# A change to a kernel

A Trainium2 kernel in raw Bass. Each change is traced through the code before it is run; then its result is given, and at the end why.

## The inputs

From the reference program:

~~~python
kernel_name = 'mk_audio_tower_d1_tok_audfeat1024_r4_a05583'
~~~

The reference program's inputs, by name, type and shape:

~~~text
x: float32 [64, 125, 128]
L0_tok_W: float32 [256, 256]
L0_tok_b: float32 [256]
L0_tok_gamma: float32 [256]
L0_tok_beta: float32 [256]
L0_attn_Wq: float32 [256, 256]
L0_attn_Wk: float32 [256, 256]
L0_attn_Wv: float32 [256, 256]
L0_attn_Wo: float32 [256, 256]
L0_ffn_router_w: float32 [256, 4]
L0_ffn_router_b: float32 [4]
L0_ffn_w1: float32 [4, 256, 1024]
L0_ffn_w3: float32 [4, 256, 1024]
L0_ffn_w2: float32 [4, 1024, 256]
~~~

## The kernel

This version passes the check below. Parts that the changes do not touch are left out, as marked.

~~~python
from contextlib import ExitStack
import concourse.bass as bass
from concourse import mybir
F32 = mybir.dt.float32
F32R = mybir.dt.float32r
I32 = mybir.dt.int32
U32 = mybir.dt.uint32
ALU = mybir.AluOpType
ACT = mybir.ActivationFunctionType
AX = mybir.AxisListType
CLIPS, SEQ, HEADS, HD = 64, 64, 16, 16
DM = HEADS * HD
TOKENS = CLIPS * SEQ
TILE = 128
PAIRS = TOKENS // (2 * TILE)
EXPERTS, FF = 4, 1024
KC = DM // 128
# ... lines 18 to 25 left out
C = {}
# ... lines 27 to 30 left out
    C[_name] = (_at, _at + _width)
# ... lines 32 to 59 left out
def wait(eng, sem, value):
    if not isinstance(value, int) or value > 0:
        eng.wait_ge(sem, value)
# ... lines 63 to 74 left out
class Shared:
    def __init__(self, nc, ctx):
        def sb(name, shape, dt=F32):
            return ctx.enter_context(nc.sbuf_tensor(name, shape, dt))
# ... lines 79 to 98 left out
def attention_phase(nc, patches, w_tok, vecs, w_qkv, w_o, w_r, consts, w13, w2, out, rows, shared):
    with ExitStack() as ctx:
        def sb(name, shape, dt=F32):
            return ctx.enter_context(nc.sbuf_tensor(name, shape, dt))
        def sem(name):
            return ctx.enter_context(nc.semaphore(name))
# ... lines 105 to 111 stand in the diff
        def k(name):
            return K[:, C[name][0]:C[name][1]]
        pt = sb("pt", [128, 2, KC, 128])
# ... lines 115 to 121 left out
        mv2 = sb("mv2", [128, 2, 2])
        sd2 = sb("sd2", [128, 2])
        rs2 = sb("rs2", [128, 2])
# ... lines 125 to 148 stand in the diff
        sd3 = sb("sd3", [128, 2])
        rs3 = sb("rs3", [128, 2])
        xrow = [sb(f"xrow{s}", [128, 2, ROW]) for s in range(2)]
        xnT = sb("xnT", [128, 2, KC, 128])
# ... lines 153 to 156 left out
        rk = sb("rk", [128, 2, 4])
        mask = [sb(f"mask{s}", [128, 2, 4]) for s in range(2)]
# ... lines 159 to 191 left out
        tabf = sb("tabf", [128, 2 * BLOCKS])
        padrow = sb("padrow", [1, EXPERTS], I32)
        chosen = shared.chosen
# ... lines 195 to 206 stand in the diff
        S["scat_hi"], S["scat_lo"] = shared.scat_hi, shared.scat_lo
        block = ctx.enter_context(nc.Block())
        @block.sync
        def _(sp):
            for dst, src, ready in ((K[:, :], consts, "embed_in"), (wtok[:, :, :], w_tok, "embed_in"),
                                    (vec[:, :, :], vecs[:, 0:3 * DM].rearrange("p (a n) -> p a n", a=3), "embed_in"),
                                    (rbias[:, :], vecs[:, 3 * DM:3 * DM + 4], "const_in"), (wqkv[:, :, :], w_qkv, "const_in"),
                                    (wo[:, :, :], w_o, "const_in"), (wr[:, :, :], w_r, "const_in")):
                if ready == "const_in" and src is w_qkv:
                    sp.dma_start(pt[:, :, :, :], patches[0]).then_inc(S["pt_in"], 16)
                sp.dma_start(dst, src).then_inc(S[ready], 16)
            def write_padding():
                sp.wait_ge(S["pad_ready"], 1)
                sp.wait_ge(S["padrow_ready"], 1)
                for e in range(EXPERTS):
                    end = sp.value_load(padrow[0:1, e:e + 1], min_val=e * REGION, max_val=e * REGION + TOKENS - 2 * TILE)
                    for at, tiles in ((0, 4), (BLOCK, 2)):
# ... lines 224 to 227 left out
            def step(i, par, front, att, back, route):
# ... lines 229 to 233 left out
                if back:
                    wait(sp, S["x2_ready"], i)
                    sp.dma_start(out[bass.ds((i - 1) * 256, 256), :].rearrange("(u p) n -> p u n", p=128),
                                 x2[:, :, :]).then_inc(S["out_stored"], 16)
                if att:
                    wait(sp, S["h_ready"], i + 1)
                    sp.dma_start(held[:, :, :], h[par][:, :, :]).then_inc(S["held_in"], 16)
# ... lines 241 to 245 left out
            sp.wait_ge(S["out_stored"], 16 * PAIRS)
        @block.tensor
        def _(pe):
            pe.wait_ge(S["embed_in"], 16 * 3)
            def distances(a, u):
                if u == 1:
                    wait(pe, S["dist_ready"], 4 * a + 2)
                for j in range(8):
                    mm = pe.matmul(DB[j // 4][:, (j % 4) * 128:(j % 4 + 1) * 128], tk[:, u, j, :],
                                   tq[:, u, j, :, :].rearrange("p g q -> p (g q)"), start=True, stop=True)
                mm.then_inc(S["d_done"], 1)
# ... lines 257 to 273 stand in the diff
                    wait(pe, S["pt_in"], 16 * (f + 1))
                    wait(pe, S["tka_ready"], 2 * f - 1)
                    for u in range(2):
                        for c in range(KC):
                            mm = pe.matmul(M0[:, u * DM:(u + 1) * DM], pt[:, u, c, :], wtok[:, c, :],
                                           start=(c == 0), stop=(c == KC - 1))
                    mm.then_inc(S["e_done"], 1)
                if att or back:
                    wait(pe, S["tka_ready"], 2 * (i + 1) if att else 2 * PAIRS)
                    wait(pe, S["tkb_ready"], 2 * (i + 1) if att else 2 * PAIRS)
                if back:
                    wait(pe, S["v_ready"], 4 * i)
# ... lines 286 to 293 stand in the diff
                                           v[1 - par][:, u, j, :, :, :].rearrange("p a b c -> p (a b c)"),
                                           start=True, stop=True)
                        mm.then_inc(S["av_done"], 1)
# ... lines 297 to 304 stand in the diff
                    wait(pe, S["an_ready"], 8 * i)
                    for u in range(2):
                        for c in range(2):
                            mm = pe.transpose(M1[:, (2 * u + c) * 128:(2 * u + c + 1) * 128],
                                              an[:, u, c, :, :].rearrange("p a b -> p (a b)"), k("ident"))
                    mm.then_inc(S["at_done"], 1)
                if att:
# ... lines 312 to 321 stand in the diff
                if front:
                    wait(pe, S["hn_ready"], 2 * f + 2)
                    for u in range(2):
                        for c in range(KC):
                            mm = pe.transpose(M3[:, (2 * u + c) * 128:(2 * u + c + 1) * 128],
                                              hn[:, u, c * 128:(c + 1) * 128], k("ident"))
                    mm.then_inc(S["ht_done"], 1)
                if att:
                    densities(a, 1, 1)
                    densities(a, 1, 0)
                if front:
# ... lines 333 to 342 stand in the diff
                        wait(pe, S["den_ready"], 4 * a + 4)
                    for u in range(2):
                        for c in range(KC):
                            mm = pe.transpose(P1[:, (2 * u + c) * 128:(2 * u + c + 1) * 128],
# ... lines 347 to 353 stand in the diff
                        for c in range(KC):
                            mm = pe.matmul(P1[:, u * 4:u * 4 + 4], xnT[:, u, c, :], wr[:, c, :],
                                           start=(c == 0), stop=(c == KC - 1))
# ... lines 357 to 363 stand in the diff
                        for m in range(8):
                            mm = pe.transpose(PS[:, 2 * u + m // 4, (m % 4) * 128:(m % 4 + 1) * 128],
                                              aug[:, u, 1, 2 * m:2 * m + 2, :, :].rearrange("p a b c -> p (a b c)"),
                                              k("ident"))
                        mm.then_inc(S["tk_done"], 1)
                        if att:
                            wait(pe, S["dist_ready"], 4 * a + 3 + u)
                        for m in range(8):
                            mm = pe.matmul(DB[u][:, m * 64:(m + 1) * 64],
                                           aug[:, u, 0, 2 * m:2 * m + 2, :, :].rearrange("p a b c -> p (a b c)"),
                                           k("fold"), start=True, stop=True)
# ... lines 375 to 387 stand in the diff
                    pe.matmul(P1[:, 24:32], k("ones"), msk, start=True, stop=True).then_inc(S["px_done"], 1)
            walk(pe, step)
        @block.vector
        def _(dve):
            dve.memset(aug[:, :, :, :, :, :], 0.0).then_inc(S["zero_ready"], 1)
# ... lines 393 to 400 stand in the diff
                    dve.memset(aug[own, u, 0, :, c, HD + 1:HD + 2], 1.0)
                    dve.memset(aug[own, u, 1, :, c, HD:HD + 1], 1.0)
                    for s in range(2):
                        last = dve.memset(v[s][own, u, :, c, :, HD:VW], 1.0)
                last.then_inc(S["init_ready"], 1)
            dve.wait_ge(S["embed_in"], 16 * 3)
            dve.tensor_copy(base[:, :], k("region")).then_inc(S["init_ready"], 1)
            dve.tensor_copy(tokno[:, :], k("number")).then_inc(S["init_ready"], 1)
            def stats(src, st, mv, p, n1, n2, ready, upto):
                dve.wait_ge(ready, upto)
                for u in range(2):
                    last = dve.bn_stats(st[:, u, :], src(u)).then_inc(S[n1], 1)
                wait_apart(dve, S["passed_dve"], S[n1], 2 * p + 2)
                for u in range(2):
                    last = dve.bn_aggr(mv[:, u, :], st[:, u, :]).then_inc(S[n2], 1)
            def inverse(sd, rs, p, n1, n2):
                dve.wait_ge(S[n1], p + 1)
                dve.reciprocal(rs[:, :], sd[:, :]).then_inc(S[n2], 1)
                dve.wait_ge(S[n2], p + 1)
            def densities(a, u):
                for half in (1, 0):
                    dve.wait_ge(S["p_done"], 4 * a + 2 * u + 2 - half)
# ... lines 423 to 430 left out
            def probabilities(a, u):
                dve.wait_ge(S["e_ready"], 2 * a + u + 1)
                if u == 0:
                    wait(dve, S["av_done"], 2 * a)
                dve.tensor_tensor(prob[:, u, :], dist[:, u, :], den[:, u, :], ALU.mult).then_inc(S["w_ready"], 1)
            def normalise(b, u):
                dve.wait_ge(S["av_done"], 2 * b + u + 1)
                for g in range(2):
                    own = slice(64 * g, 64 * g + 64)
                    den_ps = PS[own, 1 + 2 * u:3 + 2 * u, 0:16 * VW].rearrange(
                        "p k (j c d e) -> p k j c d e", j=4, c=2, d=2)[:, :, :, :, g, HD]
                    dve.reciprocal(rden[own, u, :, :, :], den_ps).then_inc(S["rden_ready"], 1)
                if u == 0:
                    wait(dve, S["at_done"], b)
                for g in range(2):
                    own = slice(64 * g, 64 * g + 64)
                    dve.wait_ge(S["rden_ready"], 4 * b + 2 * u + g + 1)
                    for q in range(2):
                        o_ps = PS[own, 1 + 2 * u + q, 0:16 * VW].rearrange(
                            "p (j c d e) -> p j c d e", j=4, c=2, d=2)[:, :, :, g, 0:HD]
                        dst = an[own, u, :, 4 * q:4 * q + 4, :].rearrange("p c j e -> p j c e")
                        dve.tensor_tensor(dst, o_ps, rden[own, u, q, :, :].unsqueeze(3).to_broadcast([64, 4, 2, HD]),
                                          ALU.mult).then_inc(S["an_ready"], 1)
            def gates(c, par):
                g0 = 5 * c
                dve.wait_ge(S["ex_ready"], c + 1)
                dve.tensor_tensor(mg[:, :, :], ex[:, :, :], mask[par][:, :, :], ALU.mult).then_inc(S["gate_step"], 1)
# ... lines 458 to 462 left out
                dve.tensor_tensor(xrow[par][:, :, DM:DM + 4], mg[:, :, :],
                                  r2[:, :].unsqueeze(2).to_broadcast([128, 2, 4]), ALU.mult).then_inc(S["gate_step"], 1)
                dve.tensor_copy(xrow[par][:, :, DM + 4:DM + 5], tokno[:, :].unsqueeze(2)).then_inc(S["gate_step"], 1)
# ... lines 466 to 468 left out
            def step(i, par, front, att, back, route):
                f, a, b = i + 1, i, i - 1
                if front:
                    dve.wait_ge(S["e_done"], f + 1)
                    wait(dve, S["yn_ready"], 2 * f)
                    dve.tensor_tensor(y[:, :, :], M0[:, :].rearrange("p (u n) -> p u n", u=2),
                                      vec[:, 0:1, :].to_broadcast([128, 2, DM]), ALU.add).then_inc(S["y_ready"], 1)
                    stats(lambda u: y[:, u, :], st1, mv1, f, "st1_ready", "mv1_ready", S["y_ready"], f + 1)
                if isinstance(i, int) and i < 0:
# ... lines 478 to 483 stand in the diff
                if front:
                    inverse(sd1, rs1, f, "sd1_ready", "rs1_ready")
                    wait(dve, S["yg_ready"], f)
# ... lines 487 to 492 stand in the diff
                    stats(lambda u: h[1 - par][:, u, :], st2, mv2, f, "st2_ready", "mv2_ready", S["h_ready"], f + 1)
                if att:
                    densities(a, 0)
                if front:
                    inverse(sd2, rs2, f, "sd2_ready", "rs2_ready")
                    wait(dve, S["ht_done"], f)
                    for u in range(2):
                        dve.tensor_scalar(hn[:, u, :], h[1 - par][:, u, :], mv2[:, u, 0:1], rs2[:, u:u + 1],
                                          ALU.subtract, ALU.mult).then_inc(S["hn_ready"], 1)
                if back:
                    dve.wait_ge(S["wo_done"], i)
                    wait(dve, S["out_stored"], 16 * (i - 1))
                    dve.wait_ge(S["held_in"], 16 * i)
# ... lines 506 to 511 stand in the diff
                    inverse(sd3, rs3, b, "sd3_ready", "rs3_ready")
                    wait(dve, S["scat_hi"], 32 * (i - 2))
                    wait(dve, S["scat_lo"], 32 * (i - 2))
                    for u in range(2):
                        dve.tensor_scalar(xrow[1 - par][:, u, 0:DM], x2[:, u, :], mv3[:, u, 0:1], rs3[:, u:u + 1],
                                          ALU.subtract, ALU.mult).then_inc(S["xn_ready"], 1)
                if att:
                    densities(a, 1)
                    add_density(a, 1)
                if front:
                    for u in range(2):
                        dve.wait_ge(S["v_done"], 2 * f + u + 1)
                        for c in range(2):
                            own = slice(64 * c, 64 * c + 64)
                            dve.tensor_copy(v[1 - par][own, u, :, c, :, 0:HD],
                                            PS[own, 2 * u + 1, 0:DM].rearrange("p (j g e) -> p j g e", j=8, g=2))\
                               .then_inc(S["v_ready"], 1)
                        dve.wait_ge(S["sq_ready"], 2 * f + u + 1)
                        if u == 0:
                            wait(dve, S["xy_done"], f)
                        dve.tensor_reduce(nrm[:, u, :, :].rearrange("p a b -> p (a b)"),
                                          sq[:, u, :].rearrange("p (a e) -> p a e", e=HD), AX.X, ALU.add)\
                           .then_inc(S["nrm_ready"], 1)
                        dve.wait_ge(S["nrm_ready"], 2 * f + u + 1)
                        dve.tensor_scalar(nrm[:, u, 0, :], nrm[:, u, 0, :], 0.25, None, ALU.mult).then_inc(S["nq_ready"], 1)
                        dve.wait_ge(S["nq_ready"], 2 * f + u + 1)
                        nq = nrm[:, u, 0, :].unsqueeze(2).to_broadcast([128, HEADS, 2])
                        nk = nrm[:, u, 1, :].unsqueeze(2).to_broadcast([128, HEADS, 2])
                        clip = k("clip").unsqueeze(1).to_broadcast([128, HEADS, 2])
# ... lines 541 to 550 stand in the diff
                                      rbias[:, :].unsqueeze(1).to_broadcast([128, 2, 4]), ALU.add).then_inc(S["lg_ready"], 1)
                    dve.wait_ge(S["lg_ready"], i)
                    g0 = 4 * b
                    for u in range(2):
                        other = lg[:, u, :].unsqueeze(1).to_broadcast([128, 4, 4])
                        this = lg[:, u, :].unsqueeze(2).to_broadcast([128, 4, 4])
                        dve.tensor_tensor(gt[:, u, :, :], other, this, ALU.is_gt).then_inc(S["gt_ready"], 1)
                        dve.tensor_tensor(ge[:, u, :, :], other, this, ALU.is_ge).then_inc(S["ge_ready"], 1)
                    dve.tensor_reduce(m1[:, :, 0], lg[:, :, :], AX.X, ALU.max).then_inc(S["rk_ready"], 1)
                    dve.wait_ge(S["gt_ready"], 4 * b + 2)
                    dve.wait_ge(S["ge_ready"], 4 * b + 2)
                    dve.tensor_tensor(gt[:, :, :, :].rearrange("p u i j -> p u (i j)"),
                                      gt[:, :, :, :].rearrange("p u i j -> p u (i j)"),
                                      k("after").unsqueeze(1).to_broadcast([128, 2, 16]), ALU.mult).then_inc(S["gt_ready"], 1)
                    dve.tensor_tensor(ge[:, :, :, :].rearrange("p u i j -> p u (i j)"),
                                      ge[:, :, :, :].rearrange("p u i j -> p u (i j)"),
                                      k("before").unsqueeze(1).to_broadcast([128, 2, 16]), ALU.mult).then_inc(S["ge_ready"], 1)
                    dve.wait_ge(S["gt_ready"], 4 * b + 3)
                    dve.wait_ge(S["ge_ready"], 4 * b + 3)
                    dve.tensor_tensor(gt[:, :, :, :], gt[:, :, :, :], ge[:, :, :, :], ALU.add).then_inc(S["gt_ready"], 1)
                    dve.wait_ge(S["rk_ready"], 2 * b + 1)
                    wait(dve, S["ex_ready"], b)
                    dve.tensor_tensor(lm[:, :, :], lg[:, :, :], m1[:, :, :].to_broadcast([128, 2, 4]), ALU.subtract)\
                       .then_inc(S["lm_ready"], 1)
                    dve.wait_ge(S["gt_ready"], 4 * b + 4)
                    dve.tensor_reduce(rk[:, :, :].rearrange("p u e -> p (u e)"),
                                      gt[:, :, :, :].rearrange("p u i j -> p (u i) j"), AX.X, ALU.add)\
# ... lines 578 to 584 stand in the diff
                    probabilities(a, 0)
                if front:
                    dve.wait_ge(S["tk_done"], 2 * f + 1)
                    if att:
                        dve.wait_ge(S["d_done"], 2 * a + 2)
                    dve.tensor_copy(tk[:, 0, 4:8, :], M1[:, :].rearrange("p (m n) -> p m n", m=4))\
                       .then_inc(S["tkb_ready"], 1)
                if front:
                    dve.wait_ge(S["tk_done"], 2 * f + 2)
                    dve.tensor_copy(tk[:, 1, 4:8, :], M3[:, :].rearrange("p (m n) -> p m n", m=4))\
                       .then_inc(S["tkb_ready"], 1)
# ... lines 596 to 607 stand in the diff
            n = [0]
            def link(ins):
                n[0] += 1
                ins.then_inc(S["tab_step"], 1)
                dve.wait_ge(S["tab_step"], n[0])
            dve.wait_ge(S["slot_step"], 14 * (PAIRS - 1) + 4)
            link(dve.tensor_tensor(cnt[:, :], base[:, :], k("region"), ALU.subtract))
            link(dve.tensor_tensor(cmpb[:, :, :], cnt[:, :].unsqueeze(2).to_broadcast([128, 4, 9]),
                                   k("steps").unsqueeze(1).to_broadcast([128, 4, 9]), ALU.is_gt))
# ... lines 617 to 620 left out
            link(dve.tensor_tensor(past[:, :, :], k("blockno").unsqueeze(1).to_broadcast([128, 4, BLOCKS]),
                                   cum[:, :].unsqueeze(2).to_broadcast([128, 4, BLOCKS]), ALU.is_ge))
            link(dve.tensor_tensor(be[:, :], past[:, 0, :], past[:, 1, :], ALU.add))
            link(dve.tensor_tensor(be[:, :], be[:, :], past[:, 2, :], ALU.add))
            link(dve.tensor_tensor(bs[:, :, :], past[:, 0:3, :], nb[:, 0:3].unsqueeze(2).to_broadcast([128, 3, BLOCKS]),
                                   ALU.mult))
            link(dve.tensor_tensor(bt1[:, :], k("blockno"), bs[:, 0, :], ALU.subtract))
            link(dve.tensor_tensor(bt1[:, :], bt1[:, :], bs[:, 1, :], ALU.subtract))
            link(dve.tensor_tensor(bt1[:, :], bt1[:, :], bs[:, 2, :], ALU.subtract))
            link(dve.tensor_scalar(bt1[:, :], bt1[:, :], float(BLOCK), None, ALU.mult))
            link(dve.tensor_scalar(bt2[:, :], be[:, :], float(REGION), None, ALU.mult))
            link(dve.tensor_tensor(brow[:, :], bt1[:, :], bt2[:, :], ALU.add))
            link(dve.tensor_scalar(bt1[:, :], brow[:, :], -1.0, float(EXPERTS * REGION), ALU.mult, ALU.add))
            link(dve.tensor_tensor(bt2[:, :], bt1[:, :], past[:, 3, :], ALU.mult))
# ... lines 635 to 637 left out
            link(dve.tensor_scalar(chosen[:, :, 0], past[:, 0, :], -1.0, 1.0, ALU.mult, ALU.add))
            for e in (1, 2):
                link(dve.tensor_tensor(chosen[:, :, e], past[:, e - 1, :], past[:, e, :], ALU.subtract))
            link(dve.tensor_copy(chosen[:, :, 3], past[:, 2, :]))
# ... lines 642 to 648 stand in the diff
                act.activation(sd[:, :], mv[:, :, 1], ACT.Sqrt, bias=k(eps)).then_inc(S[n2], 1)
            def distances(a, u):
                act.wait_ge(S["d_done"], 2 * a + u + 1)
# ... lines 652 to 660 left out
            def split(f, u):
                act.wait_ge(S["qk_done"], 2 * f + u + 1)
                wait(act, S["nrm_ready"], 2 * f + u - 1 if u else 2 * f)
                act.activation(sq[:, u, :], PS[:, 2 * u, :], ACT.Square).then_inc(S["sq_ready"], 1)
                if u == 0:
                    wait(act, S["tq_done"], 2 * f)
                for c in range(2):
                    own = slice(64 * c, 64 * c + 64)
                    act.activation(aug[own, u, :, :, c, 0:HD],
                                   PS[own, 2 * u, :].rearrange("p (a h e) -> p a h e", a=2, h=HEADS), ACT.Copy)\
                       .then_inc(S["data_ready"], 1)
# ... lines 672 to 676 left out
            def factors(f, a, u, att):
                act.wait_ge(S["tk_done"], 2 * f + u + 1)
                if att and u == 0:
                    act.wait_ge(S["d_done"], 2 * a + 2)
                act.activation(tk[:, u, 0:4, :].rearrange("p a b -> p (a b)"), PS[:, 2 * u, :], ACT.Copy)\
                   .then_inc(S["tka_ready"], 1)
                act.wait_ge(S["tq_done"], 2 * f + u + 1)
                for g in range(2):
                    own = slice(64 * g, 64 * g + 64)
                    act.activation(tq[own, u, :, g, :], DB[u][own, :].rearrange("p (m q) -> p m q", m=8),
                                   ACT.Copy).then_inc(S["tq_ready"], 1)
            def step(i, par, front, att, back, route):
                f, a, b = i + 1, i, i - 1
                if front:
                    deviation(mv1, sd1, f, "eps_tok", "mv1_ready", "sd1_ready", "rs1_ready")
                if att:
                    distances(a, 0)
                if back:
# ... lines 695 to 708 stand in the diff
                if back:
                    deviation(mv3, sd3, b, "eps_ln", "mv3_ready", "sd3_ready", "rs3_ready")
                if att:
                    roots(a, 0)
                if front:
                    split(f, 0)
                if back:
                    act.wait_ge(S["xnt_done"], i)
                    wait(act, S["lg_done"], b)
                    act.activation(xnT[:, :, :, :].rearrange("p a b c -> p (a b c)"), P1[:, :], ACT.Copy)\
                       .then_inc(S["xnT_ready"], 1)
                if att:
                    roots(a, 1)
                act.preload_act_table_set("natural_log_exp_and_others")
                if front:
# ... lines 724 to 730 left out
                if back:
                    act.wait_ge(S["lm_ready"], i)
                    wait(act, S["gate_step"], 5 * b)
                    act.activation(ex[:, :, :], lm[:, :, :], ACT.Exp).then_inc(S["ex_ready"], 1)
                if front:
                    factors(f, a, 1, att)
                if back:
                    act.wait_ge(S["px_done"], i)
                    wait(act, S["slot_ready"], 2 * b)
                    act.activation(px[:, :, :, :].rearrange("p a b c -> p (a b c)"), P1[:, 16:32], ACT.Copy)\
# ... lines 741 to 743 left out
        def _(pool):
# ... lines 745 to 749 left out
            pool.tensor_copy(pad[:, :, DM + 4:DM + 5], k("dump").unsqueeze(2)).then_inc(S["pad_ready"], 1)
            def step(i, par, front, att, back, route):
                f, a, b = i + 1, i, i - 1
                if route:
# ... lines 754 to 760 stand in the diff
                    link(1, pool.tensor_tensor(slot[:, 0, :], px[:, 0, 0, :], base[:, :], ALU.add))
                    link(2, pool.tensor_tensor(mid[:, :], px[:, 1, 0, :], base[:, :], ALU.add))
                    link(3, pool.tensor_tensor(slot[:, 1, :], px[:, 0, 1, :], mid[:, :], ALU.add))
                    link(4, pool.tensor_tensor(base[:, :], px[:, 1, 1, :], mid[:, :], ALU.add))
                    if isinstance(c, int) and c == PAIRS - 2:
                        pool.tensor_copy(padrow[:, :], base[0:1, :]).then_inc(S["padrow_ready"], 1)
                        pool.wait_ge(S["padrow_ready"], 1)
                    link(5, pool.tensor_tensor(slot[:, :, :], slot[:, :, :], mask[par][:, :, :], ALU.mult))
                    link(6, pool.tensor_tensor(t2[:, :, 0:1], mask[par][:, :, 0:1], mask[par][:, :, 1:2], ALU.add))
                    link(7, pool.tensor_tensor(t2[:, :, 1:2], t2[:, :, 0:1], mask[par][:, :, 2:3], ALU.add))
                    link(8, pool.tensor_tensor(t3[:, :, 0:1], slot[:, :, 1:2], mask[par][:, :, 0:1], ALU.mult))
                    link(9, pool.tensor_tensor(t3[:, :, 1:3], slot[:, :, 2:4], t2[:, :, :], ALU.mult))
# ... lines 773 to 782 left out
                if front:
# ... lines 784 to 788 left out
                    if back:
                        pool.wait_ge(S["held_in"], 16 * i)
                    pool.tensor_tensor(h[1 - par][:, :, :], yg[:, :, :], vec[:, 2:3, :].to_broadcast([128, 2, DM]),
                                       ALU.add).then_inc(S["h_ready"], 1)
                if route:
                    if isinstance(c, int) and c == PAIRS - 1:
                        pool.wait_ge(S["pad_out"], 16 * (2 * EXPERTS + 1))
                    wait_apart(pool, S["passed_pool"], S["gate_step"], 5 * c + 5)
                    for u in range(2):
                        for ix, done in ((ihi, "scat_hi"), (ilo, "scat_lo")):
                            pool.indirect_dma_start(rows[:, :], bass.IndirectOffsetOnAxis(ap=ix[:, u, :], axis=0),
                                                    xrow[par][:, u, :], None).then_inc(S[done], 16)
                if att:
                    for u in range(2):
                        pool.wait_ge(S["ra_ready"], 2 * a + u + 1)
# ... lines 804 to 809 stand in the diff
        def sb(name, shape, dt=F32):
            return ctx.enter_context(nc.sbuf_tensor(name, shape, dt))
        def sem(name):
            return ctx.enter_context(nc.semaphore(name))
# ... lines 814 to 820 left out
        wah = sb("wah", [128, FCH, 2, KC, 128], F32R)
        wal = sb("wal", [128, FCH, 2, KC, 128], F32R)
        wbh = sb("wbh", [128, FCH, DM], F32R)
        wbl = sb("wbl", [128, FCH, DM], F32R)
        xh = [sb(f"xh{s}", [128, KC, BLOCK], F32R) for s in range(2)]
# ... lines 826 to 831 left out
        PS = ctx.enter_context(nc.psum_tensor("PB", [128, 8, 512], F32))
        names = """ident_in gsel_ready gsum_ready gate_ready tok_ready t_done xh_ready xl_ready wah_ready wal_ready wbh_ready
            wbl_ready h1_done h3_done act1_ready hid_ready hh_ready hl_ready o_done oy_act oy_dve added passed_pool""".split()
        S = {n: sem(n) for n in names}
# ... lines 836 to 849 left out
        def _(sp):
            sp.dma_start(ident[:, :], consts[:, 0:128]).then_inc(S["ident_in"], 16)
            sp.wait_ge(shared.scat_hi, 32 * PAIRS)
            sp.wait_ge(shared.scat_lo, 32 * PAIRS)
# ... lines 854 to 893 left out
        def _(pe):
            pe.wait_ge(S["ident_in"], 16)
            def transpose_x(i):
                pe.wait_ge(S["x_in"], 16 * (i + 1))
                wait(pe, S["xh_ready"], KC * i)
                wait(pe, S["xl_ready"], KC * i)
                for c in range(KC):
                    for r in range(4):
                        mm = pe.transpose(PS[:, T + c, r * 128:(r + 1) * 128], xg[:, r, c * 128:(c + 1) * 128],
                                          ident[:, :])
                mm.then_inc(S["t_done"], 1)
            def hidden(i, par, c):
# ... lines 906 to 908 left out
                pe.wait_ge(S["xh_ready"], KC * (i + 1))
                pe.wait_ge(S["xl_ready"], KC * (i + 1))
                for w, (bank, used, done) in enumerate(((H1, "act1_ready", "h1_done"), (H3, "hid_ready", "h3_done"))):
                    wait(pe, S[used], n - 1)
                    for m in range(KC):
                        for t, (a, b) in enumerate(((wah, xh[par]), (wah, xl[par]), (wal, xh[par]))):
                            mm = pe.matmul(PS[:, bank + c % 2, :], a[:, c, w, m, :], b[:, m, :],
                                           start=(m == 0 and t == 0), stop=(m == KC - 1 and t == 2))
                    mm.then_inc(S[done], 1)
            def output(i, c):
# ... lines 919 to 926 left out
                for r in range(4):
                    for t, (a, b) in enumerate(((hh, wbh), (hh, wbl), (hl, wbh))):
                        mm = pe.matmul(PS[:, O + r // 2, (r % 2) * DM:(r % 2 + 1) * DM],
# ... lines 930 to 932 left out
                mm.then_inc(S["o_done"], 1)
# ... lines 934 to 946 left out
        def high(act, src, dst, ready):
            act.activation(dst, src, ACT.Copy).then_inc(S[ready], 1)
        def low(dve, src, hi, dst, ready):
            dve.tensor_tensor(dst, src, hi.bitcast(F32), ALU.subtract).then_inc(S[ready], 1)
        @block.scalar
        def _(act):
# ... lines 953 to 973 left out
            def body(i, par, first, last):
                for c in range(FCH):
# ... lines 976 to 978 left out
                    act.activation(act1[:, c % 2, :], PS[:, H1 + c % 2, :], ACT.Silu).then_inc(S["act1_ready"], 1)
# ... lines 980 to 1003 left out
        def _(dve):
# ... lines 1005 to 1014 left out
            def split_x(i, par):
                wait(dve, S["h3_done"], FCH * (i - 1))
                for c in range(KC):
                    dve.wait_ge(S["xh_ready"], KC * i + c + 1)
                    low(dve, PS[:, T + c, :], xh[par][:, c, :], xl[par][:, c, :], "xl_ready")
            def rows_out(i):
# ... lines 1021 to 1023 left out
                for r in range(2, 4):
                    dve.tensor_scalar(oy[:, r, :], PS[:, O + 1, (r - 2) * DM:(r - 1) * DM], gate[:, r:r + 1], None,
                                      ALU.mult).then_inc(S["oy_dve"], 1)
# ... lines 1027 to 1084 left out
def layout(x, L0_tok_W, L0_tok_b, L0_tok_gamma, L0_tok_beta, L0_attn_Wq, L0_attn_Wk, L0_attn_Wv, L0_attn_Wo,
# ... lines 1086 to 1093 left out
    wo = L0_attn_Wo.T.reshape(8, 2, HD, DM).transpose(0, 2, 1, 3).reshape(128, 2, DM)
# ... lines 1095 to 1120 left out
~~~

## The check

Each version is built for the chip and then run in the instruction-level simulator with its race detector on. The run must end, and the outputs must be finite and agree with the reference within bounds. A version can fail by a data race, a semaphore race, a deadlock, NaN or inf, wrong values, a read of memory that it has not written, or a refusal by the build. The simulator fills memory that was never written with NaN and refuses most reads of bytes that still belong to an earlier tile.

## Change 1, to the kernel above

~~~diff
--- before.py
+++ after.py
@@ -105,7 +105,11 @@
         K = sb("K", [128, NCONST])
         wtok = sb("wtok", [128, KC, DM])
         wqkv = sb("wqkv", [128, KC, 3 * DM])
+        wqkvh = sb("wqkvh", [128, KC, 3 * DM], F32R)
+        wqkvl = sb("wqkvl", [128, KC, 3 * DM], F32R)
         wo = sb("wo", [128, 2, DM])
+        woh = sb("woh", [128, 2, DM], F32R)
+        wol = sb("wol", [128, 2, DM], F32R)
         wr = sb("wr", [128, KC, EXPERTS])
         vec = sb("vec", [128, 3, DM])
         rbias = sb("rbias", [128, EXPERTS])
@@ -125,24 +129,29 @@
         h = [sb(f"h{s}", [128, 2, DM]) for s in range(2)]
         held = sb("held", [128, 2, DM])
         hn = sb("hn", [128, 2, DM])
-        hnT = sb("hnT", [128, 2, KC, 128])
+        hnTh = sb("hnTh", [128, 2, KC, 128], F32R)
+        hnTl = sb("hnTl", [128, 2, KC, 128], F32R)
         sq = sb("sq", [128, 2, 2 * DM])
         nrm = sb("nrm", [128, 2, 2, HEADS])
         aug = sb("aug", [128, 2, 2, HEADS, 2, R])
-        xb = sb("xb", [128, 2, 2, 2, HEADS])
-        yb = sb("yb", [128, 2, 2, HEADS])
+        xb = sb("xb", [128, 2, 2, 2, 2, HEADS])
+        yb = sb("yb", [128, 2, 2, 2, 2, HEADS])
         v = [sb(f"v{s}", [128, 2, 8, 2, 2, VW]) for s in range(2)]
         tk = sb("tk", [128, 2, 8, 128])
         tq = sb("tq", [128, 2, 8, 2, 64])
-        xT = sb("xT", [64, 2, 128])
-        ybd = sb("ybd", [64, HEADS * 64])
+        xs = sb("xs", [128, 2, 128], F32R)
+        yh = sb("yh", [128, 64], F32R)
+        yl = sb("yl", [128, 64], F32R)
+        ybdh = sb("ybdh", [128, HEADS, 64], F32R)
+        ybdl = sb("ybdl", [128, HEADS, 64], F32R)
         dist = sb("dist", [128, 2, 1024])
         den = sb("den", [128, 2, 1024])
         dsum = sb("dsum", [128, 2, 1024])
         prob = sb("prob", [128, 2, 1024])
         rden = sb("rden", [128, 2, 2, 4, 2])
         an = sb("an", [128, 2, 2, 8, HD])
-        at = sb("at", [128, 2, 2, 2, 64])
+        ath = sb("ath", [128, 2, 2, 2, 64], F32R)
+        atl = sb("atl", [128, 2, 2, 2, 64], F32R)
         x2 = sb("x2", [128, 2, DM])
         st3 = sb("st3", [128, 2, 6])
         mv3 = sb("mv3", [128, 2, 2])
@@ -195,12 +204,14 @@
         PS = ctx.enter_context(nc.psum_tensor("PS", [128, 8, 512], F32))
         M0, M1, M2, M3, P0, D0, D1, P1 = (PS[:, n, :] for n in range(8))
         DB, PB = (D0, D1), (P0, P1)
+        def at_bank(u):
+            return M1[:, u * 256:(u + 1) * 256].rearrange("p (c g q) -> p c g q", c=2, g=2)
         names = """const_in pt_in e_done y_ready st1_ready mv1_ready sd1_ready rs1_ready yn_ready yg_ready h_ready held_in
-            st2_ready mv2_ready sd2_ready rs2_ready hn_ready ht_done hnT_ready qk_done v_done sq_ready data_ready
-            v_ready nrm_ready nq_ready aug_ready tk_done tka_ready tkb_ready tq_done tq_ready xy_done xt_ready ybd_ready
+            st2_ready mv2_ready sd2_ready rs2_ready hn_ready ht_done hnT_ready hnTl_ready qk_done v_done sq_ready data_ready
+            v_ready nrm_ready nq_ready aug_ready tk_done tka_ready tkb_ready tq_done tq_ready xy_done xs_hi xs_ready yh_ready yl_ready ybd_ready
             d_done p_done dist_ready den_ready dsum_ready ra_ready rb_ready c_ready ln_ready e_ready w_ready
-            av_done rden_ready an_ready at_done at_ready wo_done x2_ready st3_ready mv3_ready sd3_ready rs3_ready
-            xn_ready xnt_done xnT_ready lg_done lg_ready gt_ready ge_ready rk_ready mask_ready lm_ready ex_ready
+            av_done rden_ready an_ready at_done at_ready atl_ready wo_done x2_ready st3_ready mv3_ready sd3_ready rs3_ready
+            xn_ready xnt_done xnT_ready lg_done lg_ready gt_ready ge_ready rk_ready headready lm_ready ex_ready
             px_done px_ready gate_step gate_ready tok_step slot_step slot_ready out_stored
             zero_ready padzero_ready init_ready tab_step pad_ready padrow_ready tab_ready pad_out embed_in passed_pe passed_dve passed_pool""".split()
         S = {n: sem(n) for n in names}
@@ -257,17 +268,20 @@
             def densities(a, u, g):
                 if u == 1:
                     wait(pe, S["den_ready"], 4 * a + 2 - g)
-                pe.matmul(PB[g][:, :], xT[:, u, :], ybd[:, g * 512:(g + 1) * 512],
-                          start=True, stop=True).then_inc(S["p_done"], 1)
-            def project(u):
-                for c in range(KC):
-                    mm = pe.matmul(PS[:, 2 * u, :], hnT[:, u, c, :], wqkv[:, c, 0:2 * DM],
-                                   start=(c == 0), stop=(c == KC - 1))
-                mm.then_inc(S["qk_done"], 1)
-                for c in range(KC):
-                    mm = pe.matmul(PS[:, 2 * u + 1, 0:DM], hnT[:, u, c, :], wqkv[:, c, 2 * DM:3 * DM],
-                                   start=(c == 0), stop=(c == KC - 1))
-                mm.then_inc(S["v_done"], 1)
+                wait(pe, S["ybd_ready"], 4 * a + 4 - 2 * g)
+                own = slice(g * 8, g * 8 + 8)
+                pe.matmul(PB[g][:, :], xs[:, u, :], ybdh[:, own, :].rearrange("p h q -> p (h q)"), start=True, stop=False)
+                pe.matmul(PB[g][:, :], xs[:, u, :], ybdl[:, own, :].rearrange("p h q -> p (h q)"), start=False, stop=True)\
+                  .then_inc(S["p_done"], 1)
+            def project(f, u):
+                for bank, n0, n1, done in ((2 * u, 0, 2 * DM, "qk_done"), (2 * u + 1, 2 * DM, 3 * DM, "v_done")):
+                    for t, (x, w) in enumerate(((hnTh, wqkvh), (hnTh, wqkvl), (hnTl, wqkvh))):
+                        if t == 2 and u == 0 and bank == 0:
+                            wait(pe, S["hnTl_ready"], f + 1)
+                        for c in range(KC):
+                            mm = pe.matmul(PS[:, bank, 0:n1 - n0], x[:, u, c, :], w[:, c, n0:n1],
+                                           start=(t == 0 and c == 0), stop=(t == 2 and c == KC - 1))
+                    mm.then_inc(S[done], 1)
             def step(i, par, front, att, back, route):
                 f, a, b = i + 1, i, i - 1
                 if front:
@@ -286,8 +300,8 @@
                     for u in range(2):
                         wait(pe, S["w_ready"], 2 * b + u + 1)
                         if u == 1:
-                            wait(pe, S["xt_ready"], i + 1 if att else PAIRS)
-                            wait(pe, S["ybd_ready"], i + 1 if att else PAIRS)
+                            wait(pe, S["xs_ready"], i + 1 if att else PAIRS)
+                            wait(pe, S["yl_ready"], i + 1 if att else PAIRS)
                         for j in range(8):
                             bank = PS[:, 1 + 2 * u + j // 4, (j % 4) * 4 * VW:(j % 4 + 1) * 4 * VW]
                             mm = pe.matmul(bank, prob[:, u, j * 128:(j + 1) * 128],
@@ -297,8 +311,8 @@
                 if att:
                     wait(pe, S["tq_ready"], 4 * a + 4)
                     distances(a, 0)
-                    wait(pe, S["xt_ready"], a + 1)
-                    wait(pe, S["ybd_ready"], a + 1)
+                    wait(pe, S["xs_ready"], a + 1)
+                    wait(pe, S["yl_ready"], a + 1)
                     wait(pe, S["px_ready"], i - 1)
                     densities(a, 0, 1)
                 if back:
@@ -312,10 +326,12 @@
                     densities(a, 0, 0)
                 if back:
                     wait(pe, S["at_ready"], 2 * i)
-                    for u in range(2):
-                        for g in range(2):
-                            mm = pe.matmul(M2[:, u * DM:(u + 1) * DM], at[:, u, g, :, :].rearrange("p c q -> p (c q)"), wo[:, g, :],
-                                           start=(g == 0), stop=(g == 1))
+                    wait(pe, S["atl_ready"], 2 * i)
+                    for u in range(2):
+                        for t, (x, w) in enumerate(((ath, woh), (ath, wol), (atl, woh))):
+                            for g in range(2):
+                                mm = pe.matmul(M2[:, u * DM:(u + 1) * DM], x[:, u, g, :, :].rearrange("p c q -> p (c q)"),
+                                               w[:, g, :], start=(t == 0 and g == 0), stop=(t == 2 and g == 1))
                     mm.then_inc(S["wo_done"], 1)
                 if att:
                     distances(a, 1)
@@ -333,10 +349,10 @@
                     wait(pe, S["hnT_ready"], f + 1)
                     if isinstance(i, int) and i < 0:
                         pe.wait_ge(S["const_in"], 16 * 4)
-                        pe.wait_ge(S["init_ready"], 6)
+                        pe.wait_ge(S["init_ready"], 10)
                     if back:
                         wait(pe, S["x2_ready"], i)
-                    project(0)
+                    project(f, 0)
                 if back:
                     wait(pe, S["xn_ready"], 2 * i)
                     if att:
@@ -347,7 +363,7 @@
                                               xrow[1 - par][:, u, c * 128:(c + 1) * 128], k("ident"))
                     mm.then_inc(S["xnt_done"], 1)
                 if front:
-                    project(1)
+                    project(f, 1)
                 if back:
                     wait(pe, S["xnT_ready"], i)
                     for u in range(2):
@@ -357,7 +373,7 @@
                     mm.then_inc(S["lg_done"], 1)
                 if front:
                     for u in range(2):
-                        wait(pe, S["aug_ready"], 4 * (2 * f + u + 1))
+                        wait(pe, S["aug_ready"], 6 * (2 * f + u + 1))
                         wait(pe, S["data_ready"], 2 * (2 * f + u + 1))
                         wait(pe, S["sq_ready"], 2 * f + u + 1)
                         wait(pe, S["v_ready"], 4 * f + 2 * u + 2)
@@ -375,13 +391,14 @@
                         mm.then_inc(S["tq_done"], 1)
                     wait_apart(pe, S["passed_pe"], S["den_ready"], 4 * a + 4 if att else 0)
                     for u in range(2):
-                        pe.transpose(P0[0:64, u * 128:(u + 1) * 128], xb[:, u, :, :, :].rearrange("p a b c -> p (a b c)"),
+                        pe.transpose(P0[:, u * 128:(u + 1) * 128], xb[:, u, :, :, :, :].rearrange("p s a b c -> p (s a b c)"),
                                      k("ident"))
-                        mm = pe.matmul(P0[32 * u:32 * u + 32, 256:320], yb[:, u, :, :].rearrange("p a b -> p (a b)"),
-                                       k("fold"), start=True, stop=True)
+                    for u in range(2):
+                        mm = pe.matmul(P0[:, 256:320], yb[:, u, :, :, :, :].rearrange("p s a b c -> p (s a b c)"),
+                                       k("fold"), start=(u == 0), stop=(u == 1))
                     mm.then_inc(S["xy_done"], 1)
                 if back:
-                    wait(pe, S["mask_ready"], i)
+                    wait(pe, S["headready"], i)
                     wait(pe, S["lg_ready"], i)
                     msk = mask[1 - par][:, :, :].rearrange("p a b -> p (a b)")
                     pe.matmul(P1[:, 16:24], k("tri"), msk, start=True, stop=True)
@@ -393,8 +410,9 @@
             for s in range(2):
                 dve.memset(v[s][:, :, :, :, :, :], 0.0).then_inc(S["zero_ready"], 1)
             dve.memset(tq[:, :, :, :, :], 0.0).then_inc(S["zero_ready"], 1)
-            dve.memset(xb[:, :, :, :, :], 0.0).then_inc(S["init_ready"], 1)
-            dve.wait_ge(S["zero_ready"], 4)
+            dve.memset(yb[:, :, :, :, :, :], 0.0).then_inc(S["zero_ready"], 1)
+            dve.memset(xb[:, :, :, :, :, :], 0.0).then_inc(S["init_ready"], 1)
+            dve.wait_ge(S["zero_ready"], 5)
             for c in range(2):
                 for u in range(2):
                     own = slice(64 * c, 64 * c + 64)
@@ -478,6 +496,13 @@
                     dve.wait_ge(S["const_in"], 16 * 4)
                     dve.tensor_scalar(wqkv[:, :, 0:DM], wqkv[:, :, 0:DM], -2.0, None, ALU.mult).then_inc(S["init_ready"], 1)
                     dve.wait_ge(S["init_ready"], 6)
+                    dve.tensor_copy(wqkvh[:, :, :], wqkv[:, :, :]).then_inc(S["init_ready"], 1)
+                    dve.tensor_copy(woh[:, :, :], wo[:, :, :]).then_inc(S["init_ready"], 1)
+                    dve.wait_ge(S["init_ready"], 8)
+                    dve.tensor_tensor(wqkvl[:, :, :], wqkv[:, :, :], wqkvh[:, :, :].bitcast(F32), ALU.subtract)\
+                       .then_inc(S["init_ready"], 1)
+                    dve.tensor_tensor(wol[:, :, :], wo[:, :, :], woh[:, :, :].bitcast(F32), ALU.subtract)\
+                       .then_inc(S["init_ready"], 1)
                 if back:
                     normalise(b, 0)
                     normalise(b, 1)
@@ -487,6 +512,12 @@
                     for u in range(2):
                         dve.tensor_scalar(y[:, u, :], y[:, u, :], mv1[:, u, 0:1], rs1[:, u:u + 1], ALU.subtract,
                                           ALU.mult).then_inc(S["yn_ready"], 1)
+                if back:
+                    for u in range(2):
+                        dve.wait_ge(S["at_ready"], 2 * b + u + 1)
+                        dve.tensor_tensor(atl[:, u, :, :, :].rearrange("p g c q -> p c g q"), at_bank(u),
+                                          ath[:, u, :, :, :].bitcast(F32).rearrange("p g c q -> p c g q"), ALU.subtract)\
+                           .then_inc(S["atl_ready"], 1)
                 if route:
                     gates(i - 2, par)
                 if front:
@@ -506,6 +537,11 @@
                     dve.tensor_tensor(x2[:, :, :], M2[:, :].rearrange("p (u n) -> p u n", u=2), held[:, :, :],
                                       ALU.add).then_inc(S["x2_ready"], 1)
                     stats(lambda u: x2[:, u, :], st3, mv3, b, "st3_ready", "mv3_ready", S["x2_ready"], i)
+                if front:
+                    dve.wait_ge(S["hnT_ready"], f + 1)
+                    dve.tensor_tensor(hnTl[:, :, :, :].rearrange("p a b c -> p (a b c)"), M3[:, :],
+                                      hnTh[:, :, :, :].rearrange("p a b c -> p (a b c)").bitcast(F32), ALU.subtract)\
+                       .then_inc(S["hnTl_ready"], 1)
                 if att:
                     add_density(a, 0)
                 if back:
@@ -541,10 +577,13 @@
                         neg = k("negclip").unsqueeze(1).to_broadcast([128, HEADS, 2])
                         dve.tensor_tensor(aug[:, u, 0, :, :, HD], nq, clip, ALU.mult).then_inc(S["aug_ready"], 1)
                         dve.tensor_tensor(aug[:, u, 1, :, :, HD + 1], nk, clip, ALU.mult).then_inc(S["aug_ready"], 1)
-                        dve.scalar_tensor_tensor(out=xb[:, u, u, :, :].rearrange("p c h -> p h c"), in0=nk, scalar=1.0,
-                                                 in1=neg, op0=ALU.subtract, op1=ALU.mult).then_inc(S["aug_ready"], 1)
-                        dve.scalar_tensor_tensor(out=yb[:, u, :, :].rearrange("p c h -> p h c"), in0=nq, scalar=1.0,
-                                                 in1=neg, op0=ALU.subtract, op1=ALU.mult).then_inc(S["aug_ready"], 1)
+                        for copy in range(2):
+                            dve.scalar_tensor_tensor(out=xb[:, u, copy, u, :, :].rearrange("p c h -> p h c"), in0=nk,
+                                                     scalar=1.0, in1=neg, op0=ALU.subtract, op1=ALU.mult)\
+                               .then_inc(S["aug_ready"], 1)
+                            dve.scalar_tensor_tensor(out=yb[:, u, copy, u, :, :].rearrange("p c h -> p h c"), in0=nq,
+                                                     scalar=1.0, in1=neg, op0=ALU.subtract, op1=ALU.mult)\
+                               .then_inc(S["aug_ready"], 1)
                 if back:
                     dve.wait_ge(S["lg_done"], i)
                     dve.tensor_tensor(lg[:, :, :], P1[:, 0:8].rearrange("p (u e) -> p u e", u=2),
@@ -578,7 +617,7 @@
                        .then_inc(S["rk_ready"], 1)
                     dve.wait_ge(S["rk_ready"], 2 * b + 2)
                     wait(dve, S["slot_ready"], 2 * (i - 2))
-                    dve.tensor_scalar(mask[1 - par][:, :, :], rk[:, :, :], 1.5, None, ALU.is_lt).then_inc(S["mask_ready"], 1)
+                    dve.tensor_scalar(mask[1 - par][:, :, :], rk[:, :, :], 1.5, None, ALU.is_lt).then_inc(S["headready"], 1)
                     dve.tensor_copy(ge[:, 0, 0, 0:1], k("one")).then_inc(S["ge_ready"], 1)
                     dve.wait_ge(S["ge_ready"], 4 * b + 4)
                 if att:
@@ -596,12 +635,16 @@
                     dve.wait_ge(S["xy_done"], f + 1)
                     if att:
                         dve.wait_ge(S["p_done"], 4 * a + 4)
-                    dve.tensor_copy(xT[:, :, :], P0[0:64, 0:256].rearrange("p (u n) -> p u n", u=2))\
-                       .then_inc(S["xt_ready"], 1)
-                    dve.tensor_tensor(ybd[:, :].rearrange("p (h q) -> p h q", h=HEADS),
-                                      P0[0:64, 256:320].unsqueeze(1).to_broadcast([64, HEADS, 64]),
-                                      K[0:64, C["head"][0]:C["head"][1]].unsqueeze(2).to_broadcast([64, HEADS, 64]),
-                                      ALU.mult).then_inc(S["ybd_ready"], 1)
+                    xT = P0[:, 0:256].rearrange("p (u n) -> p u n", u=2)
+                    yT = P0[:, 256:320]
+                    dve.tensor_copy(xs[:, :, :], xT).then_inc(S["xs_hi"], 1)
+                    wait(dve, S["ybd_ready"], 4 * f)
+                    dve.tensor_copy(yh[:, :], yT).then_inc(S["yh_ready"], 1)
+                    dve.wait_ge(S["xs_hi"], f + 1)
+                    dve.tensor_tensor(xs[64:128, :, :], xT[64:128], xs[64:128, :, :].bitcast(F32), ALU.subtract)\
+                       .then_inc(S["xs_ready"], 1)
+                    dve.wait_ge(S["yh_ready"], f + 1)
+                    dve.tensor_tensor(yl[:, :], yT, yh[:, :].bitcast(F32), ALU.subtract).then_inc(S["yl_ready"], 1)
                 if att:
                     probabilities(a, 1)
             walk(dve, step)
@@ -642,7 +685,7 @@
         @block.scalar
         def _(act):
             act.wait_ge(S["embed_in"], 16 * 3)
-            act.wait_ge(S["zero_ready"], 4)
+            act.wait_ge(S["zero_ready"], 5)
             def deviation(mv, sd, p, eps, n1, n2, used):
                 act.wait_ge(S[n1], 2 * p + 2)
                 wait(act, S[used], p)
@@ -695,14 +738,12 @@
                     act.wait_ge(S["at_done"], i)
                     wait(act, S["wo_done"], b)
                     for u in range(2):
-                        act.activation(at[:, u, :, :, :].rearrange("p g c q -> p c g q"),
-                                       M1[:, u * 256:(u + 1) * 256].rearrange("p (c g q) -> p c g q", c=2, g=2),
-                                       ACT.Copy).then_inc(S["at_ready"], 1)
+                        act.activation(ath[:, u, :, :, :].rearrange("p g c q -> p c g q"), at_bank(u), ACT.Copy).then_inc(S["at_ready"], 1)
                 if front:
                     deviation(mv2, sd2, f, "eps_ln", "mv2_ready", "sd2_ready", "rs2_ready")
                     act.wait_ge(S["ht_done"], f + 1)
                     wait(act, S["v_done"], 2 * f)
-                    act.activation(hnT[:, :, :, :].rearrange("p a b c -> p (a b c)"), M3[:, :], ACT.Copy)\
+                    act.activation(hnTh[:, :, :, :].rearrange("p a b c -> p (a b c)"), M3[:, :], ACT.Copy)\
                        .then_inc(S["hnT_ready"], 1)
                 if att:
                     distances(a, 1)
@@ -754,7 +795,7 @@
                     c = i - 2
                     s0 = 14 * c
                     pool.wait_ge(S["px_ready"], c + 1)
-                    pool.wait_ge(S["mask_ready"], c + 1)
+                    pool.wait_ge(S["headready"], c + 1)
                     def link(n, ins):
                         ins.then_inc(S["slot_step"], 1)
                         pool.wait_ge(S["slot_step"], s0 + n)
@@ -804,6 +845,16 @@
                         pool.wait_ge(S["rb_ready"], 2 * a + u + 1)
                         pool.tensor_tensor(dist[:, u, :], dist[:, u, :], dsum[:, u, :], ALU.add)\
                             .then_inc(S["c_ready"], 1)
+                if front:
+                    for g in (1, 0):
+                        own = slice(g * 8, g * 8 + 8)
+                        head = K[:, C["head"][0] + g * 8:C["head"][0] + g * 8 + 8].unsqueeze(2).to_broadcast([128, 8, 64])
+                        for part, dst, ready in ((yh, ybdh, "yh_ready"), (yl, ybdl, "yl_ready")):
+                            pool.wait_ge(S[ready], f + 1)
+                            if att:
+                                pool.wait_ge(S["p_done"], 4 * a + 4)
+                            pool.tensor_tensor(dst[:, own, :], part[:, :].bitcast(F32).unsqueeze(1).to_broadcast([128, 8, 64]),
+                                               head, ALU.mult).then_inc(S["ybd_ready"], 1)
             walk(pool, step)
 def mixture_phase(nc, rows, w13, w2, consts, out, shared):
     with ExitStack() as ctx:
~~~

### Trace

1. The hunks in order.
- 105: adds float32r `wqkvh/l`, `woh/l`.
- 125: `hnT`, `xT`, `ybd`, `at` become hi/lo pairs. `xb` and `yb` grow to [128,2,2,2,2,16], and `yh`, `yl` are new.
- 195: adds `at_bank` (M1) and new semaphores. `mask_ready` becomes `headready`.
- 257: `densities` issues two matmuls behind `ybd_ready`. `project` runs three passes, the third behind `hnTl_ready`.
- 286, 297: the waits move to `xs_ready` and `yl_ready`.
- 312: the Wo matmul into M2 runs three passes behind `atl_ready`.
- 333 to 357: `init_ready` 10, `aug_ready` 6 per tile.
- 375: P0 is written on 128 partitions, and the `yb` matmul accumulates over u.
- 393, 642: `yb` memset, `zero_ready` 5.
- 478: weight split on VectorE.
- 487, 506: `atl` from M1, `hnTl` from M3.
- 541: two copies each of `xb` and `yb`.
- 578, 754: the rename.
- 596: `xs`, `yh`, `yl` from P0.
- 695: ScalarE writes `ath` and `hnTh`.
- 804: GpSimd builds `ybdh/l`.

2. Counts at start-up.
- `zero_ready`: aug 1, v 2, tq 1, yb 1, total 5.
- `init_ready`: xb 1, two `last` increments, base, tokno, the scale give 6. The copies give 8 and the subtracts 10, which the PE wait matches.
- `aug_ready`: 2 + 2·2 = 6 per tile.
- The rename is applied at one increment and two printed waits. Any further use would sit in lines left out.

3. Does `ybd_ready` add up? GpSimd increments 4 times per front pair f, in the order g=1 hi, g=1 lo, g=0 hi, g=0 lo. The PE waits for `4 * a + 4 - 2 * g`. For a=0 that is 2 (g=1) and 4 (g=0). For a=15 it is 62 and 64, and pairs 0 to 15 supply 64. GpSimd increments are issued in queue order on one engine, and value 2 stands for the two g=1 products.

4. Overwrites around `ybdh`.
- GpSimd waits for `p_done` 4a+4, the last density matmul of pair a, before rewriting `ybdh/l`. The Trainium skill, "PSUM — Partial Sum Buffer", states that matmuls complete in program order.
- VectorE rewrites `yh` after `wait(dve, S["ybd_ready"], 4 * f)`: skipped at f=0, 4 at f=1, 60 at f=15. The `yl` write comes later behind the same wait.
- `xs` is rewritten after `p_done` 4a+4.
- Is there a cycle? GpSimd step i needs `yh_ready` from the end of VectorE step i, which needs only GpSimd step i−1. The PE needs those products in step i+1. No cycle forms.

5. P0 after its new readers. The last P0 reads are the `xs` subtract (`xs_ready`) and the `yl` subtract (`yl_ready`). P0 is bank 4. The u=1 AV matmul writes banks 3 and 4 (1+2+j//4), behind both waits at i+1. `densities(a, 0, 0)` follows the waits at a+1. Only VectorE reads P0 here, so no second reader shares the bank.

6. Does the `yb` accumulation survive in P0? The transposes into columns 0:256 are all issued first. Then u=0 has `start` and u=1 adds on columns 256:320. No start falls between them, and clearing bits leaves the transposed data intact. Operand shapes are 2·2·2·16 = 128 columns. The blocks of `yb` with a≠u stay zero from the memset.

7. Values of the density. Rows 0:64 of `xs` hold hi and rows 64:128 hold lo, and `yh`, `yl` are duplicated on both halves. The two matmuls sum (xh+xl)(yh+yl). This needs `head` filled for partitions 64 to 127, where the old code read `K[0:64, ...]`. The constant is built in lines left out, and no hunk touches them. This stays an open risk to the values.

8. M1, the new read `at_bank(u)` on VectorE, after `at_ready` 2b+u+1. ScalarE issues two copies back to back, with no wait between them: u=0 from columns 0:256 and u=1 from columns 256:512 of bank 1, all partitions. At i=1, b=0, VectorE waits for `at_ready` ≥ 1 and reads M1[:, 0:256]. The second ScalarE copy raises `at_ready` to 2 and is not yet covered. Is the u=0 subtract ordered against that copy?
- Earlier VectorE waits in the step are `sd1_ready` (from before the copies), `yg_ready`, `rden_ready`, `av_done` and `at_done`. None follows the u=1 copy.
- ScalarE's u=1 copy waits on nothing from VectorE's subtract.

So a ScalarE read and a VectorE read of bank 1, on the same quadrants, are unordered. The Trainium skill, "PSUM — Partial Sum Buffer", states that two engines in one bank and quadrant at once collide, read against read included, even on disjoint columns. This is a bank conflict in every back step, first at i=1.

9. Next writers of M1. `project(f, 0)` writes bank 1 after the Wo matmuls, which wait for `atl_ready` 2i. That closes the write-after-read. The rewrite of `atl` follows `at_ready`, which ScalarE raises after `wo_done` b, so earlier Wo reads are finished.

10. M3 and `hnTl`. VectorE reads M3 after `hnT_ready` f+1, raised by one ScalarE instruction, so the two readers are ordered. `project(f, 1)` writes bank 3 after the `hnTl_ready` wait in `project(f, 0)`. The rewrite of `hnTl` is covered through ScalarE's `v_done` 2f. Can it deadlock? At i=−1 the subtract needs only `ht_done`, which follows `hn_ready`, issued earlier. At i≥1 it follows `wo_done` and `x2_ready`, both raised before `project`.

11. `project` accumulation. Each bank has one group of 6 matmuls with `start` on the first. In M2, the u=0 group ends before u=1 starts, so the bit clear harms no open sum.

12. Legality and space. The float32r tiles are written by VectorE and ScalarE as in the mixture phase. The GpSimd write of float32r into `ybdh` is new, and the Trainium skill does not say whether it is allowed. All GpSimd operands are in SBUF. The 64:128 subtract starts every operand at partition 64. Growth per partition is 12 + 4 + 2 + 0.5 + 0.75 + 0.5 + 4 + 2, about 26 KiB. The total cannot be formed, since allocations are left out.

13. Weighing. A refusal at the build over space or the GpSimd output type would come first, but no printed line shows it. The `head` question would only show in final values. The unordered pair on bank 1 in step 8 stands in the printed lines, and no wait closes it. Its detection depends on the check treating read against read in one bank as a conflict. The forecast is a PSUM bank conflict at the first back step.

Verdict before the run: it fails with a data race (chance of passing: 40 in 100).

### Result

The version failed with a data race.

~~~text
PsumBankConflict: PSUM bank conflict (core 0): DVE READ(PS) and the earlier Activation READ(PS) both use PSUM bank 1, partitions 0-31, and nothing orders them: the earlier instruction is Activation instruction #47 and engine DVE is only synchronized with Activation instructions through #46.
Prior Instruction I-3415 : ACT Activation out=[dt.float32r@ath_set+256:[[512, 128], [64, 2], [128, 2], [1, 64]]] in=[dt.float32@PS_set+768:[[4096, 128], [1, 256]], 0, 1, 0] func=ActivationFunctionType.Copy  update:S[at_ready]++1
Current Instruction I-2000 : DVE TensorTensor wait:S[at_ready]>=1 out=[dt.float32r@atl_set:[[512, 128], [64, 2], [128, 2], [1, 64]]] in=[dt.float32@PS_set+512:[[4096, 128], [1, 256]], dt.float32@ath_set:[[512, 128], [64, 2], [128, 2], [1, 64]]] op=AluOpType.subtract  update:S[atl_ready]++1
~~~

## Trying a fix

Step 8 found this. Activation #47 is the u=1 copy into `ath+256` from bank 1; DVE, having waited only for `at_ready>=1`, knows #46, the u=0 copy. The subtract needs both copies finished, so its wait must count `2 * b + 2` for either u.

~~~diff
--- before.py
+++ after.py
@@ -515,5 +515,5 @@
                 if back:
                     for u in range(2):
-                        dve.wait_ge(S["at_ready"], 2 * b + u + 1)
+                        dve.wait_ge(S["at_ready"], 2 * b + 2)
                         dve.tensor_tensor(atl[:, u, :, :, :].rearrange("p g c q -> p c g q"), at_bank(u),
                                           ath[:, u, :, :, :].bitcast(F32).rearrange("p g c q -> p c g q"), ALU.subtract)\
~~~

With `2 * b + 2` both ScalarE reads of bank 1 finish before either subtract. ScalarE's second copy waits for nothing that VectorE issues from this step's subtracts on, so no cycle forms, and the next `at_ready` increments follow `wo_done`, which follows `atl_ready`. The M3 and P0 readers are already ordered. What remains is a fault the first one hid: the `head` rows 64 to 127 in left-out lines, or values from the new float32r passes. A pass is more likely than not. Chance of passing: 82 in 100.

The patched version passed the check.

The pass confirms that waiting for both ScalarE copies removes the unordered pair, and that neither the `head` rows nor the float32r passes fail this check; the patched version was not run on a chip. This cures the fault. It gives up the overlap of the u=0 subtract with the u=1 copy, which is the conflict itself. The same wait could stand once, above the `for u` loop.

## Why change 1 failed

The rule is on the page that step 8 names: two engines in one bank and quadrant at once collide, read against read included, even on disjoint columns. In the passing kernel both copies stood as well, but ScalarE was the only reader of M1 at that point.

A chip is exposed too: by that page, an overlap ends in status 1004 and wrong reads. Whether the two reads overlap in time there was not tested.

The trace in hindsight. Step 8 decided it. One supporting sentence is false: step 4 says that VectorE step i needs only GpSimd step i−1, but the `st2` statistics of that step wait for `h_ready` f+1, which GpSimd raises in step i. GpSimd raises it before its `ybd` products, and likewise `c_ready`, which `probabilities(a, 0)` needs through `e_ready`, so the conclusion that no cycle forms stands. The list of earlier VectorE waits in step 8 omits some, such as `e_done` and `rs1_ready`, but none of them follows the u=1 copy.

The message settles the doubt of step 13: the check counts read against read in one bank. Steps 2, 7 and 12 left points open: the rename, `head` on partitions 64 to 127, the space total and the GpSimd float32r write. The patched version keeps those lines, so they close for the build and the simulator only. The trace named no second fault, and the run of the patched version showed none.

To carry over. When a change adds a second engine reading a PSUM bank that another engine evacuates in several instructions, check that the new read is ordered against every one of those instructions in that bank and quadrant, not only against the one whose output is consumed. Either the new wait covers the last of them, or those it does not cover wait for the new read.
